# A change to a kernel

A Trainium2 kernel in Tile. Each change is traced through the code before it is run; then its result is given, and at the end why.

## The inputs

From the reference program:

~~~python
kernel_name = 'mk_perceiver_d2_seqx_r4_71cb23'
~~~

The reference program's inputs, by name, type and shape:

~~~text
x: float32 [2, 256, 256]
ctx_512: float32 [2, 4096, 128]
L0_xattn_Wq: float32 [256, 256]
L0_xattn_Wkv: float32 [512, 128]
L0_xattn_Wo: float32 [256, 256]
L0_attn_conv_w: float32 [256, 1, 4]
L0_attn_conv_b: float32 [256]
L0_attn_A: float32 [256, 16]
L0_attn_Bp_w: float32 [16, 256]
L0_attn_Bp_b: float32 [16]
L0_attn_Cp_w: float32 [16, 256]
L0_attn_Cp_b: float32 [16]
L0_attn_D: float32 [256]
L0_attn_gate_w: float32 [256, 256]
L0_attn_gate_b: float32 [256]
L0_attn_out_w: float32 [256, 256]
L0_attn_out_b: float32 [256]
L0_attn_ln_g: float32 [256]
L0_attn_ln_b: float32 [256]
L0_ffn_w_freq_real: float32 [256, 256]
L0_ffn_w_freq_imag: float32 [256, 256]
L0_ffn_bias: float32 [256]
L1_xattn_Wq: float32 [256, 256]
L1_xattn_bq: float32 [256]
L1_xattn_Wk: float32 [128, 256]
L1_xattn_bk: float32 [256]
L1_xattn_Wv: float32 [128, 256]
L1_xattn_bv: float32 [256]
L1_attn_wq: float32 [256, 256]
L1_attn_bq: float32 [256]
L1_attn_wk: float32 [256, 256]
L1_attn_bk: float32 [256]
L1_attn_wv: float32 [256, 256]
L1_attn_bv: float32 [256]
L1_attn_wo: float32 [256, 256]
L1_attn_bo: float32 [256]
L1_ffn_W1: float32 [8, 1024, 256]
L1_ffn_W2: float32 [8, 256, 1024]
L1_ffn_Wr: float32 [8, 256]
~~~

## The kernel

This version passes the check below. Parts that the changes do not touch are left out, as marked.

~~~python
import math
from contextlib import ExitStack
from itertools import chain
import concourse.bass as bass
import concourse.tile as tile
from concourse import mybir
from concourse.masks import make_identity
F32 = mybir.dt.float32
AF = mybir.ActivationFunctionType
ALU = mybir.AluOpType
AX = mybir.AxisListType
P = 128
B, NQ, D = 2, 256, 256
NT = B * NQ // P
NC, CD = 4096, 128
H, DH = 16, 16
NG = 4
VW = DH + 1
NS = 16
E, FF = 8, 1024
NF = FF // P
TOP_Q = min(NQ, max(1, int(math.log(NQ))))
TOP_E = 2
# ... lines 24 to 35 left out
        "baabbaabaaabaabbabbabbbbbabbbbbaaabbabbbbbbabbbbbabbbbbbbbbabbbbbbabbbbabaaaaaab",
        "abaabbabbaaabaababaababaabaaaaaabaaaabbaaaaaaaaaabaababbbbabbbaaaaaabbaaabaabbba",
        "bbaababaaaaaaaaaabbabbabbbabbaaaaaaaaababaaababbbbaaaabaaabbbbaaabababaa",
    )
)
def perceiver(tc: tile.TileContext, d: dict, out: bass.AP):
    with ExitStack() as ctx:
        again = layers(ctx, tc, d, out, general=False)
    with tc.If(again > 0):
        with ExitStack() as ctx:
            layers(ctx, tc, d, out, general=True)
def layers(ctx: ExitStack, tc: tile.TileContext, d: dict, out: bass.AP, general: bool):
    nc = tc.nc
    pool = lambda name, bufs: tc.tile_pool(name=name, bufs=bufs)
    const = ctx.enter_context(pool("const", 1))
    acts = ctx.enter_context(pool("acts", 1))
    small = ctx.enter_context(pool("small", 4))
    big = ctx.enter_context(pool("big", 1))
    first_banks = ExitStack()
# ... lines 55 to 67 stand in the diff
    nc.gpsimd.memset(negm, 0.0)
    def load(name, shape, src, eng=None):
        t = const.tile(shape, F32, tag=name, name=name)
        (eng or nc.sync).dma_start(out=t, in_=src)
        return t
    def load_w(name, eng=None):
# ... lines 74 to 95 stand in the diff
        for n in (
            "l0_wo", "l0_bcw", "l0_gate_w", "l0_out_w", "x1_wq", "x1_wkT", "x1_wv",
            "a1_wq", "a1_wk", "a1_wv", "a1_wo", "moe_wr",
        )
    )
    bcb = const.tile([P, 2 * NS], F32, tag="l0_bcb", name="l0_bcb")
    nrow = d["rows"].shape[0]
    rows = const.tile([P, nrow, D], F32, tag="rows", name="rows")
    a1_qb = const.tile([P, NG], F32, tag="a1_qb", name="a1_qb")
    a1_kb = const.tile([P, NG], F32, tag="a1_kb", name="a1_kb")
    def late(t, *src):
        def load(behind):
            nc.gpsimd.tensor_copy(t[:, 0, :1] if len(t.shape) == 3 else t[:, :1], behind)
            for o, i in src:
                nc.gpsimd.dma_start(out=o, in_=i)
        return load
    def ctxT1(c):
        o = ctxT[1][:, c * NC // 4 : (c + 1) * NC // 4]
        return late(o, (o, d["ctxT"][1, :, c * NC // 4 : (c + 1) * NC // 4]))
# ... lines 115 to 140 left out
    te, ve, se = Engine(nc.tensor), Engine(nc.vector), Engine(nc.scalar)
    def rstd_of(mv):
        n = mv.shape[1]
        r = small.tile([P, n], F32, tag="rstd", name="rstd")
# ... lines 145 to 147 left out
        se.activation(r, r, AF.Sqrt)
        yield
        return r
    def rstd_by_vector(mv):
        n = mv.shape[1]
        v = small.tile([P, n], F32, tag="rstd", name="var")
        r = small.tile([P, n], F32, tag="rstd", name="rstd")
        t = small.tile([P, n], F32, tag="rstd", name="rt")
# ... lines 156 to 159 left out
        for _ in range(4):
# ... lines 161 to 165 left out
    def normalised(src, dst, rstd_of=rstd_of):
        n = src.shape[1]
        st = small.tile([P, n, 6], F32, tag="bnst", name="bnst")
        mv = small.tile([P, n, 2], F32, tag="bnmv", name="bnmv")
        for t in range(n):
            ve.bn_stats(st[:, t, :], src[:, t, :])
            ve.bn_aggr(mv[:, t, :], st[:, t, :])
            yield
        r = yield from rstd_of(mv)
        for t in range(n):
            ve.tensor_scalar(
                dst[:, t, :], src[:, t, :], mv[:, t, 0:1], r[:, t : t + 1], ALU.subtract, ALU.mult
            )
            yield
    def turned(src, dst, ps):
        for c in range(2):
            for t in range(2):
                te.transpose(
                    ps[:, c * NQ + t * P : c * NQ + (t + 1) * P], src[:, t, c * P : (c + 1) * P], ident
                )
        yield
        se.copy(dst.rearrange("p c n -> p (c n)"), ps)
        yield
    XN = lambda b: acts.tile([P, 2, D], F32, tag=f"xn{b}", name=f"xn{b}")
    XNT = lambda b: acts.tile([P, 2, NQ], F32, tag=f"xnT{b}", name=f"xnT{b}")
    def of(b):
        return x[:, 2 * b : 2 * b + 2, :]
    def project(ps, w, cs, src):
        for c in range(2):
            te.matmul(ps, lhsT=w[:, c, cs], rhs=src[:, c, :], start=(c == 0), stop=(c == 1))
    def project_rows(ps, src, t, w):
        for c in range(2):
            te.matmul(
                ps, lhsT=src[:, c, t * P : (t + 1) * P], rhs=w[:, c, :], start=(c == 0), stop=(c == 1)
            )
    def lowest_of(m, negm):
        for qt in range(2):
            ve.tensor_scalar_mul(negm[:, qt, :, 0], m(qt), -1.0)
    def lower(q, negm, ps):
        for qt in range(2):
            te.transpose(
                ps[:, qt * P : (qt + 1) * P], negm[:, qt, :, :].rearrange("p j r -> p (j r)"), ident
# ... lines 208 to 211 left out
    def add_rows(b, src, w, bank):
        srcT = XNT(b)
        yield from turned(src, srcT, bank("ps_tr"))
        ps = bank("ps_wo")
# ... lines 216 to 218 left out
        ve.tensor_tensor(of(b), of(b), ps.rearrange("p (t e) -> p t e", t=2), ALU.add)
# ... lines 220 to 224 left out
    route = ctx.enter_context(pool("route", 1))
    above = route.tile([P, P], F32, tag="above", name="above")
# ... lines 227 to 230 left out
    dram = ctx.enter_context(tc.tile_pool(name="dram", bufs=1, space=bass.MemoryType.DRAM))
# ... lines 232 to 246 left out
    spectral = const.tile([P, 2, D], F32, tag="l0_wk", name="spectral")
    decay = const.tile([P, 2, NS], F32, tag="decay", name="decay")
    sp, U, STATE = {}, {}, {}
    def spectral_loads():
        m = large("K0", "sp").rearrange("p (i c n) -> p i c n", i=8, c=2)
# ... lines 252 to 255 left out
    def spectral_matrix(bank):
        def product(terms, dst, scale):
            ps = bank("ps_f")
            for i in range(2):
                for n, (l, r) in enumerate(terms):
                    for c in range(2):
                        te.matmul(
# ... lines 263 to 266 left out
            se.mul(dst.rearrange("p i n -> p (i n)"), ps, scale)
            yield
        yield from context_maps(bank)
        se.mul(sp["ncos"], sp["cos"], -1.0)
# ... lines 271 to 275 left out
    qk_b = const.tile([P, 4], F32, tag="qk_b", name="qk_b")
    def context_maps(bank):
        ps = bank("ps_wqT")
        for e in range(2):
            for c in range(2):
                te.transpose(
                    ps[:, e * D + c * P : e * D + (c + 1) * P], x1_wq[:, c, e * P : (e + 1) * P], ident
                )
        yield
        se.copy(x1_wq.rearrange("p e d -> p (e d)"), ps)
        yield
        ps = bank("ps_maps")
        col = lambda e, c: cols[:, e, c : c + 1]
        for i in range(2):
            for e in range(2):
                te.matmul(
# ... lines 292 to 296 left out
        lhs.append(lambda e: col(e, X1_BQ).to_broadcast([P, P]))
        for k, of_e in enumerate(lhs):
            for e in range(2):
                te.matmul(
# ... lines 301 to 304 left out
        se.copy(qk_w.rearrange("p c n -> p (c n)"), ps[:, : 2 * CD])
        se.copy(qk_b, ps[:, 2 * CD : 2 * CD + 4])
        yield
    def state_prologue(b, bank):
        yield from add_rows(b, O[b], wo0, bank)
        xn = XN(b)
        yield from normalised(of(b), xn, rstd_of if b else rstd_by_vector)
        xnT = XNT(b)
        yield from turned(xn, xnT, bank("ps_tr"))
        yield
        main = large("P", "states") if b else big.tile([P, 4368], F32, tag="V0", name="states")
        if b == 0:
            STATE["more"] = large("K2", "more")
            tc.keep_in_program_order(nc.scalar.activation(decay, cols[:, :, LOG_A : LOG_A + NS], AF.Exp))
            se.activation(decay, decay, AF.Exp, scale=-1.0)
# ... lines 320 to 328 left out
        for i in range(2):
            project(pg[:, i * NQ : (i + 1) * NQ], gate_w, slice(i * P, (i + 1) * P), xnT)
            yield
        if b == 0:
            se.copy(gT.rearrange("p c n -> p (c n)"), pg)
            pg = gT.rearrange("p c n -> p (c n)")
            yield
        for c in range(2):
            se.mul(u[:, c, :], xnT[:, c, :], cols[:, c, CONV_W + 3 : CONV_W + 4])
        yield
        for c in range(2):
            for k in range(1, 4):
                ve.scalar_tensor_tensor(
                    u[:, c, k:], xnT[:, c, : NQ - k], cols[:, c, CONV_W + 3 - k : CONV_W + 4 - k], u[:, c, k:],
# ... lines 343 to 345 left out
        if b == 0:
            minus = small.tile([P, 2, 2], F32, tag="minus", name="minus")
# ... lines 348 to 352 left out
            ):
                for c in range(2):
                    se.activation(e[:, c, :], z[:, c, :], AF.Exp, bias=minus[:, 1 - i, c : c + 1], scale=-1.0)
# ... lines 356 to 363 left out
        else:
            for c in range(2):
                se.activation(u[:, c, :], u[:, c, :], AF.Silu, bias=cols[:, c, CONV_B : CONV_B + 1])
# ... lines 367 to 372 left out
        ps = bank("ps_ut")
# ... lines 374 to 464 left out
        ve.tensor_tensor(a["xn"], a["xn"], rows[:, OUT_B, :].unsqueeze(1).to_broadcast([P, 2, D]), ALU.add)
        yield
        y = a["ub"][0]
        ps = bank("ps_y0")
# ... lines 469 to 484 left out
        ps = bank("ps_z")
# ... lines 486 to 505 left out
    def spectral_layer(b, bank):
        xn = XN(b)
        yield from normalised(of(b), xn)
        xnT = XNT(b)
# ... lines 510 to 512 left out
        ps = bank("ps_s")
# ... lines 514 to 522 left out
    def context_scores(b, bank):
        xn = XN(b)
        yield from normalised(of(b), xn)
        xnT = XNT(b)
        yield from turned(xn, xnT, bank("ps_tr"))
        qk = XN(b)[:, 0, :]
        ps = bank("ps_qk")
        for c in range(2):
            te.matmul(ps[:, :NQ], lhsT=qk_w[:, c, :], rhs=xnT[:, c, :], start=(c == 0), stop=(c == 1))
# ... lines 532 to 534 left out
        qb = small.tile([P, 2], F32, tag="qb", name="qb")
        ps = bank("ps_qb")
        for t in range(2):
            for c in range(2):
                te.matmul(
                    ps[:, t : t + 1], lhsT=xnT[:, c, t * P : (t + 1) * P], rhs=qk_b[:, 1 + c : 2 + c],
# ... lines 541 to 545 left out
        pr = [large(tag, "pr") for tag in (("V0", "P") if b else ("K1", "V1"))]
        rec = small.tile([P, 2], F32, tag="rec", name="rec")
        X1[b] = pr, rec
        exps = []
        def scores(t):
            p = pr[t]
            mp = small.tile([P, NC // 512], F32, tag="mp1", name="mp1")
            for c in range(NC // 512):
                ps = bank("ps_s1")
                s = slice(c * 512, (c + 1) * 512)
                te.matmul(ps, lhsT=qk[:, t * P : (t + 1) * P], rhs=ctxT[b][:, s], start=True, stop=True)
                yield
                ve.tensor_scalar(p[:, s], ps, 1.0, None, ALU.mult, ALU.max, accum_out=mp[:, c : c + 1])
# ... lines 559 to 562 left out
            m = small.tile([P, 1], F32, tag="m1", name="m1")
            ve.reduce_max(m, mp, axis=AX.X)
            ve.tensor_add(m, m, qb[:, t : t + 1])
            nb = small.tile([P, 1], F32, tag="nb", name="nb")
            ve.tensor_sub(nb, qb[:, t : t + 1], m)
            parts = small.tile([P, 4], F32, tag="rsp", name="rsp")
            for c in range(4):
                s = slice(c * NC // 4, (c + 1) * NC // 4)
                exps.append(
                    lambda s=s, c=c: se.activation(p[:, s], p[:, s], AF.Exp, bias=nb, accum_out=parts[:, c : c + 1])
# ... lines 573 to 580 left out
        for t in range(2):
            ve.reduce_sum(rec[:, t : t + 1], parts[t], axis=AX.X)
        ve.reciprocal(rec, rec)
        yield
    def context_sums(b, bank):
        pr, rec = X1[b]
        ve.tensor_tensor(of(b), of(b), rows[:, X1_BV, :].unsqueeze(1).to_broadcast([P, 2, D]), ALU.add)
        av = bank("av1")
        waiting = None
        def weigh(k2, pT):
            for c in range(2):
                k = 2 * k2 + c
                te.matmul(
                    av[:, :NQ], lhsT=nat[b][:, k, :], rhs=pT[:, c, :], start=(k == 0), stop=(k == NC // P - 1)
                )
        for k2 in range(NC // P // 2):
            ps = bank("ps_pt")
            for c in range(2):
                k = (2 * k2 + c) * P
                for t in range(2):
                    te.transpose(ps[:, (2 * c + t) * P : (2 * c + t + 1) * P], pr[t][:, k : k + P], ident)
            yield
            at = b * 1536 + k2 % 2 * 512
            pT = STATE["more"][:, at : at + 512].rearrange("p (c q) -> p c q", c=2)
            if k2 % 2:
                se.copy(pT, ps.rearrange("p (c q) -> p c q", c=2))
# ... lines 607 to 615 left out
        oT = XNT(b)[:, 0, :]
        ve.tensor_copy(oT, av[:, :NQ])
        yield
        ps = bank("ps_o1")
        for t in range(2):
            te.matmul(
# ... lines 622 to 631 left out
    def self_attention(b, bank):
        xn = XN(b)
        yield from normalised(of(b), xn)
        xnT = XNT(b)
        yield from turned(xn, xnT, bank("ps_tr"))
        exps = large("P" if b else "K1", "aexps")
        rest = big.tile([P, 4368], F32, tag="V0" if b else "V1", name="arest")
        QT = [rest[:, g * NQ : (g + 1) * NQ] for g in range(NG)]
        KT = [rest[:, (NG + g) * NQ : (NG + g + 1) * NQ] for g in range(NG)]
        sums = [rest[:, (2 * NG + g) * NQ : (2 * NG + g + 1) * NQ] for g in range(NG)]
        at = 3 * NG * NQ
        nv = H * VW
        vt = rest[:, at : at + 2 * (nv + 16)].rearrange("p (k r) -> p k r", k=2)
        at += 2 * (nv + 16)
        m = rest[:, at : at + 256].rearrange("p (q h) -> p q h", q=2)
        neg = rest[:, at + 256 : at + 512].rearrange("p (q j r) -> p q j r", q=2, j=4)
        nc.gpsimd.memset(rest[:, at : at + 512], 0.0)
        for g in range(NG):
            gs = slice(g * P, (g + 1) * P)
            ps = bank("ps_aqk")
            project(ps[:, :NQ], a1_wq, gs, xnT)
            project(ps[:, NQ:], a1_wk, gs, xnT)
            yield
            ve.tensor_scalar(QT[g], ps[:, :NQ], a1_qb[:, g : g + 1], DH**-0.5, ALU.add, ALU.mult)
            se.activation(KT[g], ps[:, NQ:], AF.Identity, bias=a1_kb[:, g : g + 1])
# ... lines 657 to 659 left out
        nc.gpsimd.memset(heads[:, :, :, DH], 1.0)
        ps = bank("ps_av")
        for t in range(2):
            project_rows(ps[:, t * D : (t + 1) * D], xnT, t, a1_wv)
        yield
        for t in range(2):
            ve.tensor_tensor(
                heads[:, t, :, :DH],
                ps[:, t * D : (t + 1) * D].rearrange("p (h r) -> p h r", r=DH),
                rows[:, A1_BV, :].rearrange("p (h r) -> p h r", r=DH),
# ... lines 670 to 672 left out
        def first(g, j0):
            ps = [bank("ps_am") for _ in range(2)]
            def half(qt):
                for jj in range(2):
                    r = slice(32 * (j0 + jj), 32 * (j0 + jj) + 32)
                    te.matmul(
                        ps[jj][:, qt * NQ : (qt + 1) * NQ], lhsT=QT[g][r, qt * P : (qt + 1) * P], rhs=KT[g][r, :],
                        start=True, stop=True,
                    )
            def done():
                for jj in range(2):
                    ve.reduce_max(
                        m[:, :, 4 * g + j0 + jj], ps[jj].rearrange("p (q k) -> p q k", q=2), axis=AX.X
# ... lines 686 to 688 left out
        def second(g, j0, p):
            sc = [bank("asc") for _ in range(2)]
            def half(kc):
                for jj in range(2):
                    r = slice(32 * (j0 + jj), 32 * (j0 + jj) + 32)
                    te.matmul(
                        sc[jj][:, kc * NQ : (kc + 1) * NQ], lhsT=KT[g][r, kc * P : (kc + 1) * P], rhs=QT[g][r, :],
                        start=True, stop=True,
                    )
            def done():
                for jj in range(2):
                    se.activation(p[:, j0 + jj, :], sc[jj], AF.Exp)
                    yield
            return half, done
        def weigh(g, p):
            av = bank("aav")
            for kc in range(2):
                for j in range(4):
                    te.matmul(
                        av[32 * j : 32 * j + 32, :NQ],
# ... lines 709 to 714 left out
            ve.tensor_copy(sums[g], av[:, :NQ])
            yield
        pe = lambda g: exps[:, g % 2 * 2048 : (g % 2 + 1) * 2048].rearrange("p (j n) -> p j n", j=4)
        mask = small.tile([P, 2, H], F32, tag="mask", name="mask")
        o_all = acts.tile([P, 2, D], F32, tag=f"O{b}", name="aO")
        tail = small.tile([H, 8], F32, tag="lowest", name="lowest")
        nc.gpsimd.memset(tail, LOWEST)
        def choice():
            mt = rest[:H, NG * NQ : NG * NQ + NQ + 8]
            ve.tensor_copy(mt[:, NQ:], tail)
            ps = bank("ps_mt")
            for qt in range(2):
                te.transpose(ps[:, qt * P : (qt + 1) * P], m[:, qt, :], ident)
            yield
            ve.tensor_copy(mt[:, :NQ], ps[:H, :NQ])
            yield
            top = small.tile([H, 8], F32, tag="top", name="top")
            ve.max(top, mt)
            ve.memset(top[:, TOP_Q:], LOWEST)
            left = rest[:H, : NQ + 8]
# ... lines 735 to 738 left out
            for qt in range(2):
                te.transpose(ps[:, qt * H : (qt + 1) * H], left[:, qt * P : (qt + 1) * P], ident[:H, :H])
            yield
            ve.tensor_copy(mask, ps[:, : 2 * H].rearrange("p (q h) -> p q h", q=2))
            yield
        def chosen(g):
            ps = bank("ps_ao")
            for qt in range(2):
                te.transpose(ps[:, qt * P : (qt + 1) * P], sums[g][:, qt * P : (qt + 1) * P], ident)
            yield
            o = ps[:, : 2 * P].rearrange("p (q j r) -> p q j r", q=2, r=32)
            f = small.tile([P, 2, 4], F32, tag="af", name="af")
            ve.reciprocal(f, o[:, :, :, DH])
            ve.tensor_mul(f, f, mask[:, :, 4 * g : 4 * g + 4])
            ve.tensor_tensor(
                o_all[:, :, 4 * DH * g : 4 * DH * (g + 1)].rearrange("p q (j r) -> p q j r", r=DH),
                o[:, :, :, :DH],
                f.unsqueeze(3).to_broadcast([P, 2, 4, DH]),
# ... lines 757 to 759 left out
        for n in range(NG + 3):
            one_pass, other = n < NG, 0 <= n - 2 < NG
            for jm, js in ((2, 0), (0, 2)):
                a = first(n, jm) if one_pass else None
# ... lines 764 to 775 left out
                if jm == 2 and 0 <= n - 1 < NG:
                    yield from lower(QT[n - 1], neg, bank("ps_negm"))
                for _ in range(2 if n >= NG else 0):
                    yield next(choosing, None)
            if one_pass:
                lowest_of(lambda qt: m[:, qt, 4 * n : 4 * n + 4], neg)
                yield
            if 0 <= n - 3:
                yield from weigh(n - 3, pe(n - 3))
            if n == NG:
                ve.tensor_tensor(of(b), of(b), rows[:, A1_BO, :].unsqueeze(1).to_broadcast([P, 2, D]), ALU.add)
                yield
            if n == NG + 1:
                yield from chosen(0)
                yield
            if n == NG + 2:
                for g in range(1, NG):
                    yield from chosen(g)
                    yield
# ... lines 795 to 856 stand in the diff
            nc.gpsimd.memset(vt[:, NK * HW :], 0.0)
            nc.gpsimd.memset(vt[:, : NK * HW].rearrange("p (k r) -> p k r", r=VW)[:, :, DH], 1.0)
            VT[h2] = vt
        ps = bank("ps_v")
        for c in range(4):
            k = (4 * k4 + c) * P
            te.matmul(
                ps[:, c * P : (c + 1) * P],
                lhsT=ctxT[b][:, k : k + P],
                rhs=wv0[:, 0, half * P : (half + 1) * P],
# ... lines 867 to 899 stand in the diff
    def scores(n, p):
        G, kp = divmod(n, STEPS)
        b, g = groups[G]
        two = [banks("ps_2") for _ in range(2)]
        for c in range(2):
            k = (2 * kp + c) * P
            for j in range(4):
                r = slice(32 * j, 32 * j + 32)
                te.matmul(
                    two[j // 2][:, j % 2, c * NQ : (c + 1) * NQ],
                    lhsT=KB[G % 3][r, k : k + P],
                    rhs=QT[g][r, b * NQ : (b + 1) * NQ],
                    start=True,
                    stop=True,
                )
        for k in range(2):
            se.activation(p[:, 2 * k : 2 * k + 2, :], two[k], AF.Exp)
    def weigh(n, p):
        G, kp = divmod(n, STEPS)
# ... lines 919 to 925 stand in the diff
                te.matmul(
                    AV[G][32 * j : 32 * j + 32, :NQ],
                    lhsT=vt[:, at : at + 32],
                    rhs=p[:, j, c * NQ : (c + 1) * NQ],
                    start=(kp == 0 and c == 0),
                    stop=(kp == STEPS - 1 and c == 1),
                )
        if kp == STEPS - 1:
            av = AV[G]
            AV[G] = XNT(1)[:, 0, :] if G % 2 else one.tile([P, NQ], F32, tag="av", name="av")
            ve.tensor_copy(AV[G], av[:, :NQ])
    def finished(G):
        b, g = groups[G]
        ps = bank("ps_o")
        for qt in range(2):
            te.transpose(ps[:, qt * P : (qt + 1) * P], AV[G][:, qt * P : (qt + 1) * P], ident)
        o = ps[:, : 2 * P].rearrange("p (q j r) -> p q j r", q=2, r=32)[:, :, :, :VW]
        if not general:
            two = XN(0)[:, :, : 8 * VW].rearrange("p i (q j r) -> p i q j r", q=2, r=VW)
            whole, o, same = o, two[:, 0], two[:, 1]
            ve.tensor_scalar(o, whole, BOUND, -BOUND, ALU.min, ALU.max)
            ve.tensor_tensor(same, o, whole, ALU.is_equal)
            ve.tensor_reduce(bounded[:, G : G + 1], same, axis=AX.XYZ, op=ALU.min)
        f = small.tile([P, 2, 4], F32, tag="af", name="f")
        ve.reciprocal(f, o[:, :, :, DH])
        ve.tensor_tensor(
            O[b][:, :, 4 * DH * g : 4 * DH * (g + 1)].rearrange("p q (j r) -> p q j r", r=DH),
            o[:, :, :, :DH],
            f.unsqueeze(3).to_broadcast([P, 2, 4, DH]),
            ALU.mult,
        )
# ... lines 957 to 1024 stand in the diff
            for f, *what in made.get(n, ()):
                f(*what)
            if n:
                weigh(n - 1, P_OF(n - 1))
            if i == 3 and G:
# ... lines 1030 to 1036 stand in the diff
        in_order[0] = False
    first_banks.close()
    post = ctx.enter_context(tc.tile_pool(name="post", bufs=8, space=bass.MemoryType.PSUM))
    def bank(name):
        return post.tile([P, 512], F32, tag="s", name=name)
    HOMES = ("ctx0", "ctx1", "Q", "K0", "K2", "K1", "V1")
    weights = []
    def experts(e):
        w = large(HOMES[len(weights) % len(HOMES)], "w")
        w1 = w[:, : 2 * FF].rearrange("p (c f) -> p c f", c=2)
        w2 = w[:, 2 * FF :].rearrange("p (c o) -> p c o", c=NF)
        if isinstance(e, int):
            s1, s2 = d["moe_w1"][e], d["moe_w2"][e]
        else:
            s1 = d["moe_w1"][bass.ds(e, 1)].rearrange("o k f -> (o k) f")
            s2 = d["moe_w2"][bass.ds(e, 1)].rearrange("o k f -> (o k) f")
        nc.sync.dma_start(out=w1, in_=s1.rearrange("(c p) f -> p c f", p=P))
        nc.sync.dma_start(out=w2, in_=s2.rearrange("(c p) o -> p c o", p=P))
        weights.append((w1, w2))
    LOADED = len(HOMES)
    xn5 = const.tile([P, NT, D], F32, tag="l0_wq", name="xn5")
    count = const.tile([P, P], F32, tag="l0_wv", name="count")
    nc.gpsimd.iota(count, pattern=[[1, P]], base=1, channel_multiplier=0, allow_small_or_imprecise_dtypes=True)
    logits = const.tile([P, NT, E], F32, tag="logits", name="logits")
    def router(b, bank):
        yield from normalised(of(b), xn5[:, 2 * b : 2 * b + 2, :])
        xnT = XNT(b)
        yield from turned(xn5[:, 2 * b : 2 * b + 2, :], xnT, bank("ps_tr"))
        ps = bank("ps_r")
        for t in range(2):
            project_rows(ps[:, t * E : (t + 1) * E], xnT, t, wr)
# ... lines 1068 to 1070 left out
    def later(*what):
        for f, *at in what:
            f(*at)
# ... lines 1074 to 1088 left out
    for which in "" if general else ORDER:
        next(streams[which], None)
    for which in "mba":
        for _ in streams[which]:
            pass
    for stream in streams.values():
        assert next(stream, stream) is stream
    layer0.close()
# ... lines 1097 to 1099 left out
    with pool("ffn", 1) as one:
        gathered = large("P", "gathered")
        room = big.tile([P, 4368], F32, tag="V0", name="room")
        warm = small.tile([P, 1], F32, tag="warm", name="warm")
        nc.scalar.activation(warm, xn5[:, NT - 1, :1], AF.Exp, scale=0.0)
        picked = one.tile([P, NT + 1, E], F32, tag="picked", name="picked")
        nc.vector.memset(picked[:, NT, :], 0.0)
        def at_work(n):
            ps = bank("ps_work")
            for _ in range(n):
                te.matmul(ps[:, :D], lhsT=ident, rhs=rows[:, LN_G, :], start=True, stop=True)
        over_t = lambda t: t.unsqueeze(1).to_broadcast([P, NT, E])
        over_e = lambda t: t.unsqueeze(2).to_broadcast([P, NT, E])
        lg = logits
        best = one.tile([P, TOP_E, NT], F32, tag="best", name="best")
        sel = one.tile([P, TOP_E, NT, E], F32, tag="sel", name="sel")
        rest = one.tile([P, NT, E], F32, tag="rest", name="rest")
        f = one.tile([P, NT], F32, tag="fr", name="fr")
        for i in range(TOP_E):
            of_these = rest if i else lg
            nc.vector.reduce_max(best[:, i, :], of_these, axis=AX.X)
            nc.vector.tensor_tensor(sel[:, i, :, :], of_these, over_e(best[:, i, :]), ALU.is_equal)
            nc.vector.tensor_tensor(sel[:, i, :, :], sel[:, i, :, :], over_t(rank), ALU.mult)
            nc.vector.reduce_max(f, sel[:, i, :, :], axis=AX.X)
# ... lines 1124 to 1129 left out
        ps = bank("ps_n")
        te.matmul(
            ps[:, : (NT + 1) * E], lhsT=above, rhs=picked.rearrange("p t e -> p (t e)"), start=True, stop=False
        )
        for t in range(NT):
            te.matmul(
                ps[:, (t + 1) * E : (NT + 1) * E].rearrange("p (t e) -> p t e", e=E), lhsT=ones,
                rhs=picked[:, t : t + 1, :].to_broadcast([P, NT - t, E]), start=False, stop=(t == NT - 1),
# ... lines 1138 to 1145 left out
        number = one.tile([P, NT, E], F32, tag="number", name="number")
        nc.vector.scalar_tensor_tensor(number, pos, 1.0, picked[:, :NT, :], ALU.add, ALU.mult)
        def direct(k):
# ... lines 1149 to 1152 left out
            for c in range(2):
                for t in range(NT):
                    te.matmul(
# ... lines 1156 to 1161 left out
        more = one.tile([P, E], F32, tag="more", name="more")
# ... lines 1163 to 1165 left out
        upto = one.tile([P, E], F32, tag="upto", name="upto")
        nc.vector.tensor_tensor_scan(upto, ones[:, :E], more, 0.0, ALU.mult, ALU.add)
        away = one.tile([P, E], F32, tag="away", name="away")
# ... lines 1169 to 1171 left out
        slot = one.tile([P, NT, E], F32, tag="slot", name="slot")
# ... lines 1173 to 1175 left out
        two = one.tile([P, TOP_E, NT, E], F32, tag="two", name="two")
        nc.vector.tensor_tensor(two, sel, slot.unsqueeze(1).to_broadcast([P, TOP_E, NT, E]), ALU.mult)
        both = one.tile([P, TOP_E, NT], F32, tag="both", name="both")
        nc.vector.reduce_sum(both, two, axis=AX.X)
        at = one.tile([P, TOP_E, NT], mybir.dt.int32, tag="at", name="at")
        nc.vector.tensor_copy(at, both)
        scattered = []
        for t in range(NT):
            for i in range(TOP_E):
                w = nc.gpsimd.indirect_dma_start(
                    out=x_slots, out_offset=bass.IndirectOffsetOnAxis(ap=at[:, i, t : t + 1], axis=0),
                    in_=xn5[:, t, :], in_offset=None,
                )
                for other in scattered:
                    tc.declare_no_dep(w.ins, other.ins, reason="no two tokens and choices share a slot")
# ... lines 1191 to 1193 left out
        before = one.tile([P, E - 1, E], F32, tag="before", name="before")
        nc.vector.tensor_tensor(
            before,
            upto.unsqueeze(1).to_broadcast([P, E - 1, E]),
            further.unsqueeze(2).to_broadcast([P, E - 1, E]),
            ALU.is_le,
        )
        who = one.tile([P, E - 1], F32, tag="who", name="who")
        nc.vector.reduce_sum(who, before, axis=AX.X)
        unbounded = const.tile([P, 1], mybir.dt.int32, tag="unbounded", name="unbounded")
        def again():
            return nc.values_load(unbounded[0:1, :], min_val=0, max_val=P + E)
        if not general:
            few = small.tile([P, 2], F32, tag="few", name="few")
            nc.vector.tensor_reduce(few[:, :1], bounded, axis=AX.X, op=ALU.min)
# ... lines 1209 to 1213 left out
        whoi = one.tile([P, E - 1], mybir.dt.int32, tag="whoi", name="whoi")
        nc.vector.tensor_scalar_min(whoi, who, float(E - 1))
        mx = best[:, 0, :]
        pe = one.tile([P, NT, E], F32, tag="pe", name="pe")
        nc.vector.tensor_tensor(pe, lg, mx.unsqueeze(2).to_broadcast([P, NT, E]), ALU.subtract)
        nc.scalar.activation(pe, pe, AF.Exp)
        share = one.tile([P, TOP_E, NT], F32, tag="share", name="share")
        nc.vector.tensor_tensor(share, best, best[:, :1, :].to_broadcast([P, TOP_E, NT]), ALU.subtract)
        nc.scalar.activation(share, share, AF.Exp)
        nc.scalar.activation(warm, share[:, 0, :1], AF.Silu, scale=0.0)
        sm = small.tile([P, NT], F32, tag="rsm", name="rsm")
        nc.vector.reduce_sum(sm, pe, axis=AX.X)
        nc.vector.reciprocal(sm, sm)
        nc.vector.tensor_mul(share, share, sm.unsqueeze(1).to_broadcast([P, TOP_E, NT]))
        rs = small.tile([P, NT], F32, tag="rs2", name="rs2")
        nc.vector.tensor_add(rs, share[:, 0, :], share[:, 1, :])
        nc.vector.reciprocal(rs, rs)
        nc.vector.tensor_mul(share, share, rs.unsqueeze(1).to_broadcast([P, TOP_E, NT]))
        known = one.tile([P, TOP_E, NT], mybir.dt.int32, tag="known", name="known")
        nc.vector.tensor_scalar_min(known, both, float(STORED * P - 1))
        kept = one.tile([P, TOP_E, NT], F32, tag="kept", name="kept")
# ... lines 1235 to 1238 left out
        def turn(k):
            ps = bank("ps_xs")
            for c in range(2):
                nc.tensor.transpose(ps[:, c * P : (c + 1) * P], xs[k][:, c * P : (c + 1) * P], ident)
            turn_to(k, ps)
        def hidden(k):
            ps = [bank("ps_h") for _ in range(2)]
# ... lines 1246 to 1258 left out
        def output(k):
# ... lines 1260 to 1266 left out
            if k >= STORED:
                nc.scalar.copy(Y[k], ps[:, :D])
# ... lines 1269 to 1271 left out
        def shares(k):
            m = [gathered[:, 2048 + i * 512 : 2048 + (i + 1) * 512].rearrange("p (t n) -> p t n", t=NT) for i in range(2)]
            rel = small.tile([P, TOP_E, NT], F32, tag="rel", name="rel")
# ... lines 1275 to 1282 left out
            for t in range(NT):
                nc.tensor.transpose(ps[:, t * P : (t + 1) * P], m[0][:, t, :], ident)
            SHARES[k] = gathered[:, 3072 + k % 2 * 512 : 3072 + (k % 2 + 1) * 512]
            nc.scalar.copy(SHARES[k], ps)
        def combine(ks):
            ps = [bank("ps_c") for _ in range(NT)]
# ... lines 1289 to 1296 left out
        def collect(i, t):
            row = gathered[:, (i * NT + t) * D : (i * NT + t + 1) * D]
            nc.gpsimd.indirect_dma_start(
                out=row, out_offset=None, in_=y_slots,
                in_offset=bass.IndirectOffsetOnAxis(ap=known[:, i, t : t + 1], axis=0),
# ... lines 1302 to 1345 left out
        if not general:
# ... lines 1347 to 1354 left out
def _laid_out(i):
    import numpy as np
    f = np.float32
    T = lambda a: np.ascontiguousarray(np.asarray(a).T)
    def quadrants(wT):
        w = np.asarray(wT).reshape(-1, H, DH)
        o = np.zeros((w.shape[0], H, 32), f)
        o[:, :, 1 : 1 + DH] = w
        return o.reshape(w.shape[0], H * 32)
    def quadrant_columns(v, first):
        o = np.zeros((NG, 4, 32), f)
        o[:, :, 0] = first
        o[:, :, 1 : 1 + DH] = np.asarray(v).reshape(NG, 4, DH)
        return np.ascontiguousarray(o.reshape(NG, P).T)
    one0 = np.zeros((4, 32, 1), f)
    one0[:, 0] = 1.0
    angle = np.outer(np.arange(D), np.arange(D)) % D * (2.0 * np.pi / D)
    col = lambda a: np.asarray(a).reshape(D, -1)
    wkv = np.asarray(i["L0_xattn_Wkv"])
    ctx = np.asarray(i["ctx_512"])
    return {
        "x": np.asarray(i["x"]).reshape(B * NQ, D),
        "ctxT": np.ascontiguousarray(ctx.transpose(0, 2, 1)),
# ... lines 1378 to 1384 stand in the diff
            [
                col(i[n])
                for n in (
                    "L0_attn_conv_w", "L0_attn_conv_b", "L0_attn_D", "L0_attn_gate_b",
                    "L1_xattn_bq", "L1_xattn_bk", "L0_attn_A",
                )
            ],
            axis=1,
        ),
        "l0_bcw": np.concatenate([T(i["L0_attn_Bp_w"]), T(i["L0_attn_Cp_w"])], axis=1),
        "l0_bcb": np.concatenate([i["L0_attn_Bp_b"], i["L0_attn_Cp_b"]]).reshape(2 * NS, 1),
        "l0_gate_w": T(i["L0_attn_gate_w"]),
        "l0_out_w": T(i["L0_attn_out_w"]),
        "rows": np.stack(
            [
                np.asarray(i[n])
                for n in (
                    "L0_attn_out_b", "L0_attn_ln_g", "L0_attn_ln_b", "L0_ffn_bias",
                    "L1_xattn_bv", "L1_attn_bv", "L1_attn_bo",
# ... lines 1404 to 1411 left out
        "x1_wkT": T(i["L1_xattn_Wk"]),
        "x1_wv": i["L1_xattn_Wv"],
        "a1_wq": quadrants(T(i["L1_attn_wq"])),
        "a1_wk": quadrants(T(i["L1_attn_wk"])),
        "a1_wv": T(i["L1_attn_wv"]),
        "a1_wo": T(i["L1_attn_wo"]),
        "a1_qb": quadrant_columns(i["L1_attn_bq"], 0.0),
        "a1_kb": quadrant_columns(i["L1_attn_bk"], 1.0),
        "moe_wr": T(i["L1_ffn_Wr"]),
# ... lines 1421 to 1423 left out
def kernel(**inputs):
# ... lines 1425 to 1433 left out
    out = nc.dram_tensor("out_x", (B * NQ, D), F32, kind="ExternalOutput").ap()
# ... lines 1435 to 1437 left out
    return r.results[0]["out_x"].reshape(B, NQ, D)
~~~

## The check

Each version is built for the chip and then run in the instruction-level simulator with its race detector on. The run must end, and the outputs must be finite and agree with the reference within bounds. A version can fail by a data race, a semaphore race, a deadlock, NaN or inf, wrong values, a read of memory that it has not written, or a refusal by the build. The simulator fills memory that was never written with NaN and refuses most reads of bytes that still belong to an earlier tile. Tile gives a tile its slot at its first write; tiles of one tag take their slots in the order in which the code first writes them, while other ready work may be reordered; a deadlock over slots is found when the kernel is built. The race detector takes semaphore waits and drains, with what follows from them, as order. Queue order serves between TensorE's matmuls and transposes, except in the row-tile case below; on another engine it does not order a compute instruction's write after an earlier compute instruction's read, whatever the distance. It also counts as data races, when nothing orders them, two engines on one PSUM bank and 32-partition quadrant, reads included; two matmuls from different row tiles of one tiling mode into one bank and quadrant; and two Pool instructions in which different Q7 cores both read or both write the same 16 partitions, the cores being counted from each operand's start partition. A wait on an engine's compute instruction covers its earlier compute instructions. Most reads of SBUF or PSUM bytes last written under another tensor's name are refused, padding included.

## Change 1, to the kernel above

~~~diff
--- before.py
+++ after.py
@@ -55,13 +55,13 @@
     psum = lambda name, bufs: first_banks.enter_context(
         tc.tile_pool(name=name, bufs=bufs, space=bass.MemoryType.PSUM)
     )
-    ps2, ps1, psa = psum("ps2", 3), psum("ps1", 1), psum("psa", 1)
+    pools = {"": psum("ps0", 8)}
     def bank(name):
-        return ps1.tile([P, 512], F32, tag="bank", name=name)
+        return pools[""].tile([P, 512], F32, tag="bank", name=name)
     def large(tag, name):
         return big.tile([P, 4096], F32, tag=tag, name=name)
     def banks(name):
-        return ps2.tile([P, 2, 512], F32, tag="banks", name=name)
+        return pools["pairs"].tile([P, 2, 512], F32, tag="banks", name=name)
     ident = const.tile([P, P], F32, tag="ident", name="ident")
     make_identity(nc, ident)
     negm = const.tile([P, 2, 4, 32], F32, tag="negm", name="negm")
@@ -74,22 +74,31 @@
         src = d[name]
         k, n = src.shape
         return load(name, [P, k // P, n], src.rearrange("(c p) n -> p c n", p=P), eng)
-    x = load("x", [P, NT, D], d["x"].rearrange("(t p) e -> p t e", p=P))
-    wk0 = load_w("l0_wk")
-    wq0 = load_w("l0_wq")
+    x = const.tile([P, NT, D], F32, tag="x", name="x")
+    ctxT = [large(f"ctx{b}", f"ctxT{b}") for b in range(B)]
+    def load_x(b):
+        nc.sync.dma_start(
+            out=x[:, 2 * b : 2 * b + 2, :], in_=d["x"][b * NQ : (b + 1) * NQ].rearrange("(t p) e -> p t e", p=P)
+        )
+    def load_ctxT(b, c, eng):
+        s = slice(c * NC // 4, (c + 1) * NC // 4)
+        eng.dma_start(out=ctxT[b][:, s], in_=d["ctxT"][b, :, s])
+    load_x(0)
+    wk0 = load("l0_wk", [P, P], d["l0_wk"], nc.scalar)
+    wkc = load("l0_wkc", [P, D], d["l0_wkc"], nc.scalar)
+    load_ctxT(0, 0, nc.sync)
+    wq0 = const.tile([P, 2, NG * P], F32, tag="l0_wq", name="l0_wq")
+    wq_src = d["l0_wq"].rearrange("(c p) n -> p c n", p=P)
+    nc.scalar.dma_start(out=wq0[:, :, :P], in_=wq_src[:, :, :P])
+    wv0 = load_w("l0_wv", nc.scalar)
+    for c in range(1, 4):
+        load_ctxT(0, c, nc.sync)
+    nc.sync.dma_start(out=wq0[:, :, P:], in_=wq_src[:, :, P:])
+    load_x(1)
     one0 = const.tile([P, 1], F32, tag="one0", name="one0")
     nc.gpsimd.memset(one0, 0.0)
     for j in range(4):
         nc.gpsimd.memset(one0[32 * j : 32 * j + 1, :], 1.0)
-    ctxT = [large(f"ctx{b}", f"ctxT{b}") for b in range(B)]
-    def load_ctxT(b, c, eng):
-        s = slice(c * NC // 4, (c + 1) * NC // 4)
-        eng.dma_start(out=ctxT[b][:, s], in_=d["ctxT"][b, :, s])
-    load_ctxT(0, 0, nc.sync)
-    load_ctxT(0, 1, nc.sync)
-    wv0 = load_w("l0_wv")
-    load_ctxT(0, 2, nc.sync)
-    load_ctxT(0, 3, nc.sync)
     cols = const.tile([P, 2, d["cols"].shape[1]], F32, tag="cols", name="cols")
     wo0, bcw, gate_w, out_w, x1_wq, x1_wkT, x1_wv, a1_wq, a1_wk, a1_wv, a1_wo, wr = (
         const.tile([P, d[n].shape[0] // P, d[n].shape[1]], F32, tag=n, name=n)
@@ -795,62 +804,63 @@
         for _ in choosing:
             yield
         yield from add_rows(b, o_all, a1_wo, bank)
-    head = large("V1", "head")
-    xn = head[:, : NT * D].rearrange("p (t e) -> p t e", t=NT)
-    xnT = head[:, NT * D : 2 * NT * D].rearrange("p (c n) -> p c n", c=2)
-    for _ in normalised(x, xn):
-        pass
-    for c in range(2):
-        ps = bank("ps_tr")
-        for t in range(NT):
-            nc.tensor.transpose(ps[:, t * P : (t + 1) * P], xn[:, t, c * P : (c + 1) * P], ident)
-        if c:
-            nc.scalar.copy(xnT[:, c, :], ps)
-        else:
-            nc.vector.tensor_copy(xnT[:, c, :], ps)
     O = [acts.tile([P, 2, D], F32, tag=f"O{b}", name=f"O{b}") for b in range(B)]
     layer0 = ExitStack()
     one = layer0.enter_context(pool("l0x", 1))
     qk = large("Q", "qk")
     QT = [qk[:, g * NT * P : (g + 1) * NT * P] for g in range(NG)]
     KCS = [qk[:, (NG + i) * 512 : (NG + i + 1) * 512] for i in range(4)]
-    def queries(g):
+    head = large("V1", "head")
+    if not general:
+        KCS += [head[:, 2048 + i * 512 : 2048 + (i + 1) * 512] for i in range(4)]
+    XNS = {}
+    def normal(b):
+        if b:
+            xn, xnT = XN(1), XNT(0)
+        else:
+            xn = head[:, : 2 * D].rearrange("p (t e) -> p t e", t=2)
+            xnT = head[:, 2 * D : 4 * D].rearrange("p (c n) -> p c n", c=2)
+        for _ in normalised(of(b), xn, rstd_by_vector if b else rstd_of):
+            yield
+        ps = bank("ps_tr")
+        for c in range(2):
+            for t in range(2):
+                te.transpose(ps[:, c * NQ + t * P : c * NQ + (t + 1) * P], xn[:, t, c * P : (c + 1) * P], ident)
+        ve.tensor_copy(xnT.rearrange("p c n -> p (c n)"), ps)
+        XNS[b] = xnT
+    def queries(g, b):
         ps = bank("ps_q")
-        for c in range(2):
-            te.matmul(ps, lhsT=wq0[:, c, g * P : (g + 1) * P], rhs=xnT[:, c, :], start=(c == 0), stop=(c == 1))
-        ve.tensor_scalar_mul(QT[g], ps, DH**-0.5)
+        project(ps[:, :NQ], wq0, slice(g * P, (g + 1) * P), XNS[b])
+        ve.tensor_scalar_mul(QT[g][:, b * NQ : (b + 1) * NQ], ps[:, :NQ], DH**-0.5)
     groups = [(b, g) for b in range(B) for g in range(NG)]
     NK = NC // P
     STEPS = NK // 2
     HW = 8 * VW
     chunks = NC // 512
-    seen = chunks if general else 1
+    SEEN = 256
     VT, KC, AV = {}, {}, {}
-    wkc = one.tile([P, H * DH], F32, tag="wkc", name="wkc")
-    nc.gpsimd.tensor_copy(
-        wkc.rearrange("p (h r) -> p h r", r=DH),
-        wk0[:, 0, :].rearrange("p (h r) -> p h r", r=32)[:, :, 1 : 1 + DH],
-    )
     KB = [large(f"K{i}", f"KB{i}") for i in range(3)]
-    def blank(i, c, copy):
-        copy(KB[i][:, c * 1024 : (c + 1) * 1024], one0.to_broadcast([P, 1024]))
-    def keys(h2, c):
+    def blank(i, first=0):
+        for c in range(first, NC, 1024):
+            n = min(1024, NC - c)
+            nc.gpsimd.tensor_copy(KB[i][:, c : c + n], one0.to_broadcast([P, n]))
+    def keys(h2, c, copy):
         b, half = divmod(h2, 2)
         ps = bank("ps_k")
         te.matmul(
             ps, lhsT=wkc[:, half * P : (half + 1) * P], rhs=ctxT[b][:, c * 512 : (c + 1) * 512],
             start=True, stop=True,
         )
-        KC[h2, c] = KCS[(h2 * chunks + c) % 4]
-        ve.tensor_copy(KC[h2, c], ps)
+        KC[h2, c] = KCS[c if h2 == 0 and not general else (h2 * chunks + c) % 4]
+        copy(KC[h2, c], ps)
     def place(G, c):
         kc = KC[G // 2, c]
         for j in range(4):
             at = 64 * (G % 2) + 16 * j
-            (nc.scalar if G == 1 else nc.sync).dma_start(
+            nc.sync.dma_start(
                 out=KB[G % 3][32 * j + 1 : 32 * j + 1 + DH, c * 512 : (c + 1) * 512], in_=kc[at : at + DH, :]
             )
-    def values_of(h2, k4):
+    def values_of(h2, k4, copy):
         b, half = divmod(h2, 2)
         if k4 == 0:
             vt = big.tile([P, NK * HW + 16], F32, tag=f"V{half}", name="V")
@@ -867,33 +877,36 @@
                 start=True,
                 stop=True,
             )
-        ve.tensor_copy(
+        copy(
             VT[h2][:, 4 * k4 * HW : 4 * (k4 + 1) * HW].rearrange("p (k r) -> p k r", r=VW)[:, :, :DH],
             ps.rearrange("p (k r) -> p k r", r=DH),
         )
     def greatest(G):
         b, g = groups[G]
-        mp = small.tile([P, 2, 4, seen], F32, tag="mp", name="mp")
-        for c in range(seen):
+        m = None
+        for k in range(0, NC if general else SEEN, SEEN):
+            two = [banks("ps_1") for _ in range(2)]
             for qt in range(2):
-                two = [banks("ps_1") for _ in range(2)]
                 for j in range(4):
                     r = slice(32 * j, 32 * j + 32)
                     te.matmul(
-                        two[j // 2][:, j % 2, :],
+                        two[j // 2][:, j % 2, qt * SEEN : (qt + 1) * SEEN],
                         lhsT=QT[g][r, (2 * b + qt) * P : (2 * b + qt + 1) * P],
-                        rhs=KB[G % 3][r, c * 512 : (c + 1) * 512],
+                        rhs=KB[G % 3][r, k : k + SEEN],
                         start=True,
                         stop=True,
                     )
-                for k in range(2):
-                    ve.reduce_max(mp[:, qt, 2 * k : 2 * k + 2, c], two[k], axis=AX.X)
-                yield
-        m = mp[:, :, :, 0]
-        if seen > 1:
-            m = small.tile([P, 2, 4], F32, tag="m", name="m")
-            ve.reduce_max(m, mp, axis=AX.X)
-        lowest_of(lambda qt: m[:, qt, :], negm)
+            yield
+            mp = small.tile([P, 4, 2], F32, tag="mp", name="mp")
+            for i in range(2):
+                ve.reduce_max(
+                    mp[:, 2 * i : 2 * i + 2, :], two[i].rearrange("p j (q n) -> p j q n", q=2), axis=AX.X
+                )
+            if m is not None:
+                ve.tensor_tensor(mp, mp, m, ALU.max)
+            m = mp
+            yield
+        lowest_of(lambda qt: m[:, :, qt], negm)
         yield
         for _ in lower(QT[g][:, b * NQ : (b + 1) * NQ], negm, bank("ps_negm")):
             pass
@@ -919,7 +932,7 @@
         b, g = groups[G]
         vt = VT[2 * b + g // 2]
         if kp == 0:
-            AV[G] = psa.tile([P, 512], F32, tag="av", name="av")
+            AV[G] = pools["sums"].tile([P, 512], F32, tag="av", name="av")
         for c in range(2):
             for j in range(4):
                 at = (2 * kp + c) * HW + (4 * (g % 2) + j) * VW
@@ -957,68 +970,96 @@
     NM = STEPS * len(groups)
     exps = large("P", "exps")
     P_OF = lambda n: exps[:, n % 2 * 2048 : (n % 2 + 1) * 2048].rearrange("p (j n) -> p j n", j=4)
+    bounded = const.tile([P, len(groups)], F32, tag="bounded", name="bounded")
     made = {}
     def at(n, *what):
         made.setdefault(n, []).append(what)
-    for h2 in range(B * 2):
-        for c in range(chunks):
-            n = max(2 * c - 4, -1) if h2 == 0 else 2 * STEPS * h2 - 16 + 2 * c
-            if (h2, c) != (0, 0):
-                at(n, keys, h2, c)
-                at(n, place, 2 * h2, c)
-            else:
-                at(n, keys, h2, c)
-            at(n + (1 if h2 else 4), place, 2 * h2 + 1, c)
-        for k4 in range(NK // 4):
-            at(2 * k4 - 1 if h2 == 0 else 2 * STEPS * (h2 - 1) + (STEPS + 1 if h2 == 1 else 2) + 2 * k4, values_of, h2, k4)
-    for g in range(1, NG):
-        at(4 * g - 1, queries, g)
-    for c in range(4):
-        at(c, blank, 1, c, ve.tensor_copy)
-        at(4 + c, blank, 2, c, ve.tensor_copy)
-    bounded = const.tile([P, len(groups)], F32, tag="bounded", name="bounded")
-    queries(0)
-    for c in range(4):
-        blank(0, c, nc.scalar.copy)
-    ps = bank("ps_k")
-    nc.tensor.matmul(ps, lhsT=wk0[:, 0, :P], rhs=ctxT[0][:, :512], start=True, stop=True)
-    nc.scalar.activation(KB[0][:, :512], ps, AF.Identity, bias=one0)
+    def run(steps):
+        for _ in steps:
+            pass
+    def first_keys():
+        ps = bank("ps_k")
+        te.matmul(ps, lhsT=wk0, rhs=ctxT[0][:, :512], start=True, stop=True)
+        se.activation(KB[0][:, :512], ps, AF.Identity, bias=one0)
+    def steady_banks():
+        pools[""] = psum("ps1", 1)
+        pools["pairs"] = psum("ps2", 3)
+        pools["sums"] = psum("psa", 1)
+    blank(0, 512)
     if general:
+        first_banks.close()
+        steady_banks()
         for f in LATE:
-            f(xn[:, 0, :1])
+            f(wkc[:, :1])
         route_constants(O[1][:, 0, :])
-        for i in (1, 2):
-            for c in range(4):
-                blank(i, c, ve.tensor_copy)
-        for g in range(1, NG):
-            queries(g)
+        first_keys()
+        blank(1)
+        blank(2)
+        for b in range(B):
+            run(normal(b))
+            for g in range(NG):
+                queries(g, b)
         for G in range(len(groups)):
             if G % 2 == 0:
                 for c in range(chunks):
-                    keys(G // 2, c)
+                    keys(G // 2, c, ve.tensor_copy)
                     for k in range(2):
                         if (G, c, k) != (0, 0, 0):
                             place(G + k, c)
                 for k4 in range(NK // 4):
-                    values_of(G // 2, k4)
-            for _ in greatest(G):
-                pass
+                    values_of(G // 2, k4, ve.tensor_copy)
+            run(greatest(G))
             for n in range(G * STEPS, (G + 1) * STEPS):
                 scores(n, P_OF(n))
                 weigh(n, P_OF(n))
             finished(G)
         spectral_loads()
     else:
+        for c in range(4, chunks):
+            at(c - 4, keys, 0, c, ve.tensor_copy)
+            at(c - 4, place, 0, c)
+            at(c - 3, values_of, 0, c, ve.tensor_copy)
+        for c in range(chunks):
+            at(2 + c, place, 1, c)
+        for h2 in range(1, B * 2):
+            for c in range(chunks):
+                n = STEPS * (2 * h2 - 1) + 2 * c
+                at(n, keys, h2, c, ve.tensor_copy)
+                at(n, place, 2 * h2, c)
+                at(n + 1, place, 2 * h2 + 1, c)
+                n += 1 if h2 == 1 else 2 - STEPS
+                at(n, values_of, h2, c, ve.tensor_copy)
+        for g in range(1, NG):
+            at(2 * g + 4, queries, g, 0)
+        at(40, lambda: run(normal(1)))
+        for g in range(NG):
+            at(44 + 2 * g, queries, g, 1)
         for i, f in enumerate(LATE):
-            at(20 + i, lambda f=f: f(KCS[0][:, :1]))
+            at(20 + i, lambda f=f, i=i: f(P_OF(20 + i)[:, 3, :1]))
         at(50, route_constants, O[1][:, 0, :])
         at(NM - STEPS - 4, spectral_loads)
         in_order[0] = True
-        for _ in greatest(0):
-            pass
-        for f, *what in made[-1]:
-            f(*what)
-        nxt = None
+        first_keys()
+        keys(0, 0, se.copy)
+        run(normal(0))
+        keys(0, 1, se.copy)
+        place(0, 1)
+        values_of(0, 0, se.copy)
+        blank(1)
+        blank(2)
+        queries(0, 0)
+        values_of(0, 1, se.copy)
+        first_banks.close()
+        steady_banks()
+        nxt = greatest(0)
+        next(nxt)
+        for c in (2, 3):
+            keys(0, c, se.copy)
+            place(0, c)
+        next(nxt)
+        for c in (2, 3):
+            values_of(0, c, se.copy)
+        run(nxt)
         for n in range(NM):
             G, i = divmod(n, STEPS)
             scores(n, P_OF(n))
@@ -1030,7 +1071,7 @@
                 finished(G - 1)
             if i == 9 and G + 1 < len(groups):
                 nxt = greatest(G + 1)
-            if i >= 9 and nxt:
+            if i >= 9 and G + 1 < len(groups):
                 next(nxt, None)
         weigh(NM - 1, P_OF(NM - 1))
         finished(len(groups) - 1)
@@ -1378,7 +1419,8 @@
         "ctx": ctx,
         "one0": one0.reshape(P, 1),
         "l0_wq": quadrants(T(i["L0_xattn_Wq"])),
-        "l0_wk": quadrants(T(wkv[:D])),
+        "l0_wk": quadrants(T(wkv[:D]))[:, :P],
+        "l0_wkc": T(wkv[:D]),
         "l0_wv": T(wkv[D:]),
         "l0_wo": T(i["L0_xattn_Wo"]),
         "cols": np.concatenate(
~~~

### Trace

1. The diff, hunk by hunk.
 - PSUM pools: `ps2, ps1, psa` become `pools = {"": psum("ps0", 8)}`. `steady_banks()` later opens 1 "bank", 3 pair slots and 1 "sums".
 - Loads: `x` is loaded in halves. `wk0` is now [P,P], `wkc` is a DMA-loaded const tile, and `wq0` loads in two pieces.
 - Head: `xn`/`xnT` for both batches are replaced by `normal(b)`. `queries(g, b)` writes 256 columns. `KCS` gains four buffers in `head` (tag V1).
 - `blank`, `keys`, `values_of` take a first column or a copy engine.
 - `greatest`: 256 keys seen, both query tiles in one pair of bank pairs, with a `yield` between matmuls and `reduce_max`.
 - Schedule: new `at(...)` times and a new prologue. The loop guard is changed.
 - `_laid_out`: `l0_wk` sliced to 128 columns, `l0_wkc` added.

2. PSUM space. ps0 is 8 x 2 KiB = 8 banks. It is closed before `steady_banks()`, which takes 1 + 3x2 + 1 = 8 banks. `pools["pairs"]` and `pools["sums"]` are first used in `greatest(0)` and `weigh`, after `steady_banks()` in both branches. The total fits.

3. Weights. `wkv[:D]` transposed is [128,256], which matches `wkc` [P, D]. The quadrant layout is [128,512], and its first 128 columns match `wk0` [P, P], which only `first_keys` reads. The tag `l0_wk` is shared with `spectral`, whose 2 KiB still sets the slot size. `wkc` moves 1 KiB from `one` to `const`, so growth is small.

4. Does `KB[0]` have unwritten columns? `blank(0, 512)` runs c = 512, 1536, 2560 (n = 1024) and 3584 (n = 512). Columns 0 to 511 come from the Identity activation with `bias=one0`, over all 128 partitions. Every column has a writer before `scores(0)`.

5. Key and value timing.
 - Group 0: chunks 4..7 are placed at n = 0..3. `scores(n)` reads columns 256n onward, so chunk 4 is needed at n = 8. Values for chunk 4 arrive at n = 1, needed by `weigh(8)`.
 - Group 1: `place(1, c)` runs at n = 2..9, before `greatest(1)` and `scores(16)`.
 - h2 = 1: keys at 16..30 and values at 17..31, needed at n = 32.
 - `place(3, 0)` at n = 17 overwrites `KB[0]`, last scored at n = 15.
 - h2 = 3: values at 66..80. The V1 tile they replace is last read by `weigh(63)` at n = 64.

6. Does `head` lose data to `VT[1]`, tag V1? `XNS[0]` is last read by `queries(3, 0)` at n = 10, and the `KCS[4..7]` halves by `place(1, 7)` at n = 9. `VT[1]` is first written at n = 17, later than both.

7. `normal(1)` at n = 40 writes xn1 and xnT0. `AV` uses xnT1 and `finished` uses xn0, so the tags are disjoint. `queries(g, 1)` at 44..50 precede `greatest(4)` at n = 57.

8. Bank conflicts in `greatest`. Row group j writes `two[j // 2][:, j % 2, ...]`, so the four row groups take four different banks. The two `qt` halves of one bank come from the same row group. `start=True` on the second half clears bits, not data, as the Trainium skill's PSUM page says. `reduce_max` takes [P,2,2,256] into [P,2,2], so the shapes agree.

9. Pair slots across the new `yield`. There are three slots. At i = 9 the loop runs `scores(9)` (tiles a0, a1), then `next(nxt)` writes g0 and g1 and stops at the `yield` before `reduce_max`. At i = 10 the first statement is `scores(10)`, which needs b0 and b1. Once the exps of a0 and a1 are done, g0 and g1 still hold two slots and b0 takes the third. The first matmul with j = 2 (c = 0) writes b1 and has no slot until a `reduce_max` of g0 or g1 finishes. In the removed code, `reduce_max` on both pairs came right after their matmuls, before the `yield`, so nothing unread was held across a step.

10. Can that `reduce_max` run while TensorE waits? It sits in `next(nxt)` at i = 10, after the `made` entries of the step. For G = 0, n = 10, `at(2 * g + 4, queries, g, 0)` with g = 3 gives `queries(3, 0)`: TensorE `project`, then `ve.tensor_scalar_mul(QT[g]...)`. `in_order[0] = True` is set before the prologue, and `te`, `ve`, `se` are `Engine` wrappers. The wrapper's body is left out; its flag's name and the `tc.keep_in_program_order` call printed elsewhere point to program order per engine. With that order:
 - VectorE: `reduce_max(g0)` follows the `queries(3, 0)` multiply.
 - The multiply needs the `project` matmuls.
 - TensorE: those matmuls follow `scores(10)`, including the b1 matmul.
 - The b1 matmul needs the slot that `reduce_max` releases.

 This is a closed cycle.

11. Is there any escape through slot choice? Three slots cannot hold g0, g1, b0 and b1, whichever slot each takes, and first writes of one tag keep code order. Later groups repeat the cycle. G = 1, i = 10 (n = 26) has `keys(1, 5, ve.tensor_copy)`, a TensorE matmul followed by a VectorE copy. G = 2, i = 10 (n = 42) has `values_of(2, 4, ve.tensor_copy)`.

12. The prologue avoids this. Between its first two `next(nxt)` calls the copies are `se.copy`, and no `scores` intervenes. The general branch runs `greatest` to its end before `scores`, and `in_order` is not set there.

13. The late loads read `P_OF(20 + i)[:, 3, :1]` after `scores(20 + i)` wrote it, since `made` comes after `scores` in the step. The default `i=i` fixes each index.

14. Weighing. Data flow, tags and shapes hold in the steps above. The one fault met is the cycle over the pair slots at n = 10, which does not depend on timing if both wrapped engines keep program order. A slot deadlock is found when the kernel is built, so it would come before any value or race. The doubt left is the unprinted body of `Engine`: if VectorE may move `reduce_max` ahead, the cycle opens. The forecast is a deadlock.

Verdict before the run: it deadlocks (chance of passing: 30 in 100).

### Result

The version deadlocked.

~~~text
DeadlockException: Deadlock detected!
Tile V_1264 (needed by I-1265, InstMemset from kernel.py::867) is waiting for a slot of tag 'V0' of pool 'big' (bufs=1); all of that tag's slots are held by V_180.
Tile sp_3259 (needed by I-3260, InstDMACopy from kernel.py::264) is waiting for a slot of tag 'K0' of pool 'big' (bufs=1); all of that tag's slots are held by KB0_140.
Tile w_5724 (needed by I-5725, InstDMACopy from kernel.py::1094) is waiting for a slot of tag 'ctx0' of pool 'big' (bufs=1); all of that tag's slots are held by ctxT0_78.
Tile nat0_4484 (needed by I-4485, InstDMACopy from kernel.py::531) is waiting for a slot of tag 'Q' of pool 'big' (bufs=1); all of that tag's slots are held by qk_138.
Tile V_735 (needed by I-736, InstMemset from kernel.py::867) is waiting for a slot of tag 'V1' of pool 'big' (bufs=1); all of that tag's slots are held by head_139.
Tile count_3696 (needed by I-3697, InstIota from kernel.py::1100) is waiting for a slot of tag 'l0_wv' of pool 'const' (bufs=1); all of that tag's slots are held by l0_wv_88.
Tile ps_2_558 (needed by I-561, InstMatmult from kernel.py::147) is waiting for a slot of tag 'banks' of pool 'ps2' (bufs=3); all of that tag's slots are held by ps_1_547, ps_1_548, ps_2_557.
If the tiles on a line above must be live at the same time, raise bufs= for their tag or give some of them another tag.
  line 1477, in kernel: with tile.TileContext(nc) as tc:
~~~

## Trying a fix

Steps 9 and 10 found this fault: `ps_2_558`, needed by matmul I-561, lacks one of the 3 `banks` slots, held by `ps_1_547`, `ps_1_548` and `ps_2_557`. The `yield` before `reduce_max` set it off; the maxima must follow their matmuls in one step.

~~~diff
--- before.py
+++ after.py
@@ -897,5 +897,4 @@
                         stop=True,
                     )
-            yield
             mp = small.tile([P, 4, 2], F32, tag="mp", name="mp")
             for i in range(2):
~~~

Both `reduce_max` calls now precede the next step's `scores` and `made` entries in VectorE order, and need only matmuls already issued, so the pair slots come free. Two yields remain per non-general `greatest`, enough for the two bare `next(nxt)` calls; no space is added. The other message lines name tiles written later, likely mere followers. A race or wrong values hidden behind the deadlock are the remaining risk; a pass is more likely. Chance of passing: 77 in 100.

The patched version passed the check.

The run confirms that the deadlock is gone and that no second fault hid behind it in this check; the patched version was not run on a chip. The patch cures the fault. It gives up one line of the change: the pause between the matmuls and `reduce_max`. "must follow their matmuls in one step" is too strong: `next(nxt)` moved between `scores` and the `made` entries would likely serve too, though untried.

## Why change 1 failed

The deciding rule is the message's: a tile waits until a slot of its tag is released, and here three slots meet four live tiles. The read that would release one stands behind work that waits for it. Before the change, `greatest` called `reduce_max` ahead of its `yield`, so no unread pair was carried into the next step's `scores`.

On a chip. The build stops while the instructions are being ordered, so no program exists and nothing reaches a chip.

The trace in hindsight. Steps 9 and 10 decided it. Step 10 rested on the left-out body of `Engine`; the deadlock, and the pass of the patched version once the `yield` is gone, fit program order per engine and speak against the doubt that step 14 kept open, though that body is not printed. Step 5 is false in "needed at n = 32": `greatest(2)` already reads chunk 0 of `KB[2]` at n = 25, placed at n = 16, and the values are first read by `weigh(32)`, issued at n = 33. Step 11's "Later groups repeat the cycle" is too wide: at G = 6, i = 10 (n = 106) no printed `made` entry puts a VectorE instruction between `scores` and `reduce_max`, so the cycle would not close there. Its two examples, n = 26 and n = 42, were not run, since the build stopped first.

To carry over. When a `yield` is put between the writes of a pool's tiles and the read that frees them, count the tag's live tiles against `bufs` at the next step, and check whether the freeing read is queued behind work that waits for a slot.
